# A change to a kernel

A Trainium2 kernel in Tile for eight cores. Each change is traced through the code before it is run; then its result is given, and at the end why.

## The inputs

From the reference program:

~~~python
kernel_name = 'mk_cond_resid_d2_seqx_r2_7f5997'
_drawn_inputs = setup_float32
def setup_float32(seed: int=0):
    np.random.seed(seed)
    _w = jnp.asarray
    def _rec_inputs():
        import jax
        import jax.numpy as jnp
        _rk = jax.random.key(0)
        x = -0.000125 + 0.9999 * jax.random.normal(jax.random.fold_in(_rk, 1), (8, 512, 512), jnp.float32)
        _lenS = 512 - jax.random.randint(jax.random.fold_in(_rk, 7), (8,), 0, max(1, 512 // 4) + 1, jnp.int32)
        _lenS2 = 512 - jax.random.randint(jax.random.fold_in(_rk, 8), (8,), 0, max(1, 512 // 4) + 1, jnp.int32)
        cond_1024 = 0.00513981 + 1.0024 * jax.random.normal(jax.random.fold_in(_rk, 11), (8, 512), jnp.float32)
        return (x, cond_1024)
    x, cond_1024 = _rec_inputs()
    def _L0_cond_setup():
        import jax, jax.numpy as jnp
        import numpy as np
        IN_FEATURES = 512
        OUT_FEATURES = 512
        BATCH = 32
        SEQ = 512
        EPS = 1e-08
        key = jax.random.key(0)
        k1, k2, k3 = jax.random.split(key, 3)
        Efou = jax.random.normal(k1, (BATCH, SEQ, IN_FEATURES), dtype=jnp.float32)
        y = jax.random.normal(k2, (BATCH, IN_FEATURES), dtype=jnp.float32)
        weight = jax.random.normal(k3, (IN_FEATURES, OUT_FEATURES), dtype=jnp.float32)
        return {'Efou': Efou, 'y': y, 'weight': weight}
    _L0_cond_all = _L0_cond_setup()
    _L0_cond_in = {k: v for k, v in _L0_cond_all.items() if k in ('weight',)}
    del _L0_cond_all
    def _L1_cond_setup():
        import jax, jax.numpy as jnp
        import numpy as np
        EPS = 1e-08
        key = jax.random.key(0)
        ks = jax.random.split(key, 8)
        B, S, D, H = (8, 1024, 512, 512)
        scale = 1.0 / np.sqrt(D)
        return {'input_seq': jax.random.normal(ks[0], (B, S, D), dtype=jnp.float32), 'initial_hidden': jax.random.normal(ks[1], (B, H), dtype=jnp.float32), 'W_f': jax.random.normal(ks[2], (H, D), dtype=jnp.float32) * scale, 'b_f': jnp.zeros((H,), dtype=jnp.float32), 'W_i': jax.random.normal(ks[3], (H, D), dtype=jnp.float32) * scale, 'b_i': jnp.zeros((H,), dtype=jnp.float32), 'W_h': jax.random.normal(ks[4], (H, D), dtype=jnp.float32) * scale, 'b_h': jnp.zeros((H,), dtype=jnp.float32)}
    _L1_cond_all = _L1_cond_setup()
    _L1_cond_in = {k: v for k, v in _L1_cond_all.items() if k in ('W_f', 'b_f', 'W_i', 'b_i', 'W_h', 'b_h')}
    del _L1_cond_all
    return {'x': x, 'cond_1024': cond_1024, 'L0_cond_weight': _L0_cond_in['weight'], 'L1_cond_W_f': _L1_cond_in['W_f'], 'L1_cond_b_f': _L1_cond_in['b_f'], 'L1_cond_W_i': _L1_cond_in['W_i'], 'L1_cond_b_i': _L1_cond_in['b_i'], 'L1_cond_W_h': _L1_cond_in['W_h'], 'L1_cond_b_h': _L1_cond_in['b_h']}
def setup_float32(seed=0):
    import zlib
    import numpy as np
    out = dict(_drawn_inputs(seed))
    spreads = {'L1_cond_b_f': (0.0, 0.8), 'L1_cond_b_i': (0.0, 0.8), 'L1_cond_b_h': (0.0, 0.8)}
    factors = {'L1_cond_W_f': 6.228, 'L1_cond_W_i': 7.557, 'L1_cond_W_h': 4.47}
    for name, (base, spread) in spreads.items():
        noise = np.random.default_rng([zlib.crc32(name.encode()), seed]).standard_normal(out[name].shape)
        drawn = base * np.exp(spread * noise) if base else spread * noise
        out[name] = jnp.asarray(drawn.astype(out[name].dtype))
    for name, factor in factors.items():
        out[name] = (out[name] * factor).astype(out[name].dtype)
    return out
def setup_inputs():
    return {k: jnp.asarray(v).astype(jnp.bfloat16) for k, v in setup_float32(0).items()}
~~~

## The kernel

This version passes the check below.

~~~python
import math
from concourse import mybir
import concourse.bass as bass
from concourse.libnrt import (
    PhysicalAddress,
    get_dma_mask_from_physical,
    logical_to_physical_core_id,
)
ACT = mybir.ActivationFunctionType
OP = mybir.AluOpType
ET = mybir.EngineType
BF = mybir.dt.bfloat16
F32 = mybir.dt.float32
F16 = mybir.dt.float16
GATES = ("L1_cond_W_f", "L1_cond_W_i", "L1_cond_W_h")
EPS = 1e-8
BIG = 1e23
SCALE = 2.0**-63
P = 128
S = 512
D = 512
HC = 256
NH = D // HC
CORES = 8
DIE = 4
NT = D // P
INV = (2, 3)
FIRST = range(7)
ORDER = (0, 2, 1, 3)
def input_shard_spec():
    b = ("core_a", "core_b", "hbm")
    gate = (("core_a", "core_b"), "hbm")
    return {"x": (b, None, None), "cond_1024": (b, None), **{w: gate for w in GATES}}
def _target(arm):
    base = arm.logical - arm.logical % CORES
    return [
        logical_to_physical_core_id(base + r, arm.node_id_4, trn_type="TRN2")
        for r in range(CORES)
    ]
def _sem(n, rank):
    return 11 + FIRST.index(n) if n in FIRST and rank >= DIE else 3 + n
def _engines(arm, phys, ranks):
    return sum(bin(get_dma_mask_from_physical(phys[r], phys[0])).count("1") for r in ranks)
def kernel(tc, ins, outs):
    nc = tc.nc
    out = outs[0]
    x, cond, W = ins["x"], ins["cond_1024"], ins["L0_cond_weight"]
    gate_w = [ins[w] for w in GATES]
    gate_b = [ins["L1_cond_b_f"], ins["L1_cond_b_i"], ins["L1_cond_b_h"]]
    V, A, G, T = nc.vector, nc.scalar, nc.gpsimd, nc.tensor
    with (
        tc.sbuf_pool(name="sb", bufs=1) as sb,
        tc.tile_pool(name="ps", bufs=1, space=bass.MemoryType.PSUM) as ps,
    ):
        def t(name, shape, dt=BF):
            return sb.tile(shape, dt, name=name)
        def bank(tag, bufs):
            def make(name, shape=(P, 512), dt=F32):
                return ps.tile(list(shape), dt, name=name, tag=tag, bufs=bufs)
            return make
        atile, gtile = bank("a", 4), bank("g", 4)
        crow = t("crow", [NT, P])
        cbn = t("cbn", [P, 3 * NT])
        gn = t("gn", [P, 3, 2 * P])
        xn = t("xn", [P, 4, D])
        wn = t("wn", [P, 4, D])
        xv = x[0].rearrange("(c p) i -> p c i", p=P)
        wv = W.rearrange("(k p) o -> p k o", p=P)
        nc.sync.dma_start(out=xn[:, 0:2], in_=xv[:, 0:2])
        nc.sync.dma_start(out=crow[:], in_=cond.rearrange("u (k q) -> (u k) q", q=P))
        nc.sync.dma_start(out=xn[:, 2:4], in_=xv[:, 2:4])
        nc.sync.dma_start(out=wn[:, 0:1], in_=wv[:, 0:1])
        for g in range(3):
            nc.sync.dma_start(out=gn[:, g], in_=gate_w[g][:, :])
        for ks in (slice(1, 2), slice(2, 4)):
            nc.sync.dma_start(out=wn[:, ks], in_=wv[:, ks])
        ident = t("ident", [P, P])
        ones = t("ones", [P, 512])
        epsc = t("epsc", [P, 1], F32)
        h0 = t("h0", [P, NT], F32)
        cb = t("cb", [P, 3 * NT], F32)
        nb = t("nb", [P, 3 * NT], F32)
        ys = t("ys", [P, NT], F32)
        mine = [t(f"mine{g}", [P, 2 * P]) for g in range(3)]
        every = [t(f"every{g}", [P, CORES, 2 * P]) for g in range(3)]
        xT = t("xT", [P, 4, S])
        ws = t("ws", [P, 4, D])
        wsq = t("wsq", [P, 4, D])
        dl = t("dl", [P, NT], F32)
        dd = t("dd", [P, NT], F32)
        x1T = t("x1T", [P, 4, S])
        x1m = t("x1m", [P, 2, S])
        dh0 = t("dh0", [P, NT, P])
        pieces = [(hh, st) for hh in range(NH) for st in range(4)]
        big = [t(f"big{n}", [P, CORES, HC]) for n in range(len(pieces))]
        res = [t(f"res{n}", [P, HC]) for n in range(len(pieces))]
        rT = [t(f"rT{st}", [P, D]) for st in range(4)]
        tri = [t(f"tri{hh}", [P, P]) for hh in range(NH)]
        low = t("low", [P, P])
        pre = [t(f"pre{hh}", [P, 2, S + 1], F32) for hh in range(NH)]
        ep = [t(f"ep{hh}", [P, 2, S]) for hh in range(NH)]
        H = [
            dict(
                ab=t(f"ab{n}", [P, 2, S], BF if n in INV else F32),
                q=t(f"q{n}", [P, S]),
                u=t(f"u{n}", [P, S]),
                w=t(f"w{n}", [P, S], F32),
                sF=t(f"sF{n}", [P, 2, S], F32),
                lgF=t(f"lgF{n}", [P, 2, S], F32),
                pre=pre[n // 2][:, n % 2],
                ar=t(f"ar{n}", [P, S], F32),
                ic=t(f"ic{n}", [P, S]),
                cc=t(f"cc{n}", [P, S]),
                er=t(f"er{n}", [P, S]),
                ep=ep[n // 2][:, n % 2],
                rn=t(f"rn{n}", [P, S]),
            )
            for n in range(NT)
        ]
        with (
            tc.collective(
                replica_groups=[list(range(CORES))],
                shared_outs=[b[:] for b in every + big],
                sems=3 + len(pieces) + len(FIRST) + 1,
            ) as cc,
            tc.manual_schedule(engines={ET.PE, ET.Activation, ET.DVE, ET.Pool}),
        ):
            A.preload_act_table_set("natural_log_exp_and_others")
            G.memset(ident[:], 0.0)
            G.affine_select(out=ident[:], in_=ident[:], compare_op=OP.not_equal, fill=1.0, base=0, pattern=[[-1, P]], channel_multiplier=1)
            for g in range(3):
                G.dma_start(out=cbn[:, g * NT : (g + 1) * NT], in_=gate_b[g].rearrange("(k q) -> q k", q=P))
            V.memset(ones[:], 1.0)
            V.memset(epsc[:], EPS)
            for n in range(NT):
                V.memset(H[n]["pre"][:, 0:1], 0.0)
            V.memset(low[:], SCALE)
            all_k = [ones, low]
            for hh in range(NH):
                G.affine_select(out=tri[hh][:], in_=all_k[hh][:, 0:P], compare_op=OP.is_ge, fill=0.0, base=0, pattern=[[1, P]], channel_multiplier=-1)
            warm = atile("warm")
            def warmup(n):
                for _ in range(n):
                    T.matmul(warm[:], ones[:, 0:P], ones[:], start=True, stop=True)
            xp = [gtile(f"xp{k}", (P, 512), BF) for k in range(4)]
            def x_half(k, cs):
                for c in cs:
                    T.transpose(xp[k][:, c * P : (c + 1) * P], xn[:, c, k * P : (k + 1) * P], ident[:])
            mp = []
            def g_turn(g, make):
                mp.append(make(f"mp{g}", (P, 2 * P), BF))
                for k in range(2):
                    T.transpose(mp[g][:, k * P : (k + 1) * P], gn[:, g, k * P : (k + 1) * P], ident[:])
            def share(g, eng):
                eng(mine[g][:], mp[g][:])
                cc.remote_dma_broadcast_einops(every[g][:], mine[g][:], remote_sem=cc.sems[g], repeat="R p f -> S p R f")
            def scaled(k):
                V.tensor_scalar(ws[:, k], wn[:, k], ys[:, k : k + 1], None, OP.mult)
            warmup(4)
            for k in range(4):
                x_half(k, (0, 1))
            ccp = atile("ccp", (P, NT), BF)
            T.transpose(ccp[:], crow[:], ident[0:NT, 0:NT])
            V.tensor_scalar(ys[:], ccp[:], 1.0 / math.sqrt(D), None, OP.mult)
            V.tensor_copy(h0[:], ccp[:])
            x_half(0, (2, 3))
            V.tensor_copy(xT[:, 0, :], xp[0][:])
            g_turn(0, atile)
            share(0, V.tensor_copy)
            for k in (1, 2, 3):
                x_half(k, (2, 3))
            A.activation(ws[:, 0], wn[:, 0], ACT.Identity, scale=ys[:, 0:1])
            V.tensor_copy(xT[:, 1, :], xp[1][:])
            A.copy(xT[:, 2, :], xp[2][:])
            scaled(1)
            A.activation(wsq[:, 1], wn[:, 1], ACT.Square, scale=ys[:, 1:2])
            G.tensor_tensor(wsq[:, 0], ws[:, 0], ws[:, 0], OP.mult)
            x1p = [atile(f"x1p{o}") for o in range(4)]
            def mix(k, o):
                T.matmul(x1p[o][:], ws[:, k, o * P : (o + 1) * P], xT[:, k, :], start=(k == 0), stop=(k == 3))
            for o in range(4):
                mix(0, o)
            g_turn(1, gtile)
            share(1, A.copy)
            A.copy(xT[:, 3, :], xp[3][:])
            for o in range(4):
                mix(1, o)
            for k in (2, 3):
                scaled(k)
            for k in (2, 3):
                V.tensor_tensor(wsq[:, k], ws[:, k], ws[:, k], OP.mult)
            mix(2, 0)
            vps = gtile("vps")
            for q in range(4):
                for v in range(4):
                    T.matmul(vps[:, v : v + 1], wsq[:, q, v * P : (v + 1) * P], ones[:, 0:1], start=(q == 0 and v == 0), stop=(q == 3 and v == 3))
            mix(3, 0)
            for o in (1, 2, 3):
                mix(2, o)
                mix(3, o)
            A.activation(dl[:], vps[:, 0:NT], ACT.Ln, bias=epsc[:])
            A.activation(dd[:], dl[:], ACT.Exp, scale=-0.5)
            for o in (1, 3):
                A.activation(x1m[:, o // 2], x1p[o][:], ACT.Identity, scale=dd[:, o : o + 1])
            G.tensor_tensor(x1T[:, 1], x1m[:, 0], xT[:, 1], OP.add)
            for o in (0, 2):
                V.scalar_tensor_tensor(x1T[:, o], x1p[o][:], dd[:, o : o + 1], xT[:, o], OP.mult, OP.add)
            def gate(p, g, n, ks):
                for k in ks:
                    w = every[g][:, 2 * n + k // 2, (k % 2) * P : (k % 2 + 1) * P]
                    T.matmul(p[:], w, x1T[:, k], start=(k == ORDER[0]), stop=(k == ORDER[-1]))
            def bias(g, n):
                return cb[:, g * NT + n : g * NT + n + 1]
            def sigmoid(p, g, n):
                A.activation(H[n]["ab"][:, g], p[:], ACT.Sigmoid, bias=bias(g, n))
            def sums(n):
                h = H[n]
                V.scalar_tensor_tensor(h["sF"][:, 0], h["ab"][:, 0], EPS, h["ab"][:, 1], OP.add, OP.add)
                V.scalar_tensor_tensor(h["sF"][:, 1], h["sF"][:, 0], EPS, h["ab"][:, 0], OP.mult, OP.add)
            def exps(p, g, n):
                A.activation(H[n]["ab"][:, g], p[:], ACT.Exp, scale=-1.0, bias=nb[:, g * NT + n : g * NT + n + 1])
            def invert(n):
                ab = H[n]["ab"][:]
                V.tensor_scalar(ab, ab, BIG, 1.0, OP.min, OP.add)
            def widen(n):
                V.tensor_scalar(H[n]["u"][:], H[n]["ab"][:, 1], EPS, 1.0, OP.mult, OP.add)
            def product(n):
                V.tensor_tensor(H[n]["q"][:], H[n]["ab"][:, 0], H[n]["u"][:], OP.mult)
            def scale_b(n):
                G.tensor_scalar(H[n]["w"][:], H[n]["ab"][:, 1], 1.0 / EPS, 0.0, OP.mult, OP.add)
            def sum_b(n):
                H[n]["s"] = gtile(f"s{n}")
                T.matmul(H[n]["s"][:], ident[:], H[n]["ab"][:, 1], start=True, stop=False)
            def sum_q(n):
                T.matmul(H[n]["s"][:], ident[:], H[n]["q"][:], start=False, stop=True)
            def sum_F(n):
                G.tensor_tensor(H[n]["sF"][:, 1], H[n]["q"][:], H[n]["w"][:], OP.add)
            def log_s(n):
                A.activation(H[n]["lgF"][:, 0], H[n]["s"][:], ACT.Ln, scale=SCALE)
            def log_F(n):
                A.activation(H[n]["lgF"][:, 1], H[n]["sF"][:, 1], ACT.Ln, scale=EPS * SCALE)
            def logs(n):
                h = H[n]
                A.activation(h["lgF"][:], h["sF"][:], ACT.Ln)
            def prefix(n):
                h = H[n]
                V.tensor_tensor_scan(h["pre"][:, 1:], h["lgF"][:, 1], h["lgF"][:, 0], 0.0, OP.add, OP.subtract)
            def cand(n):
                h = H[n]
                cp = atile(f"cp{n}")
                gate(cp, 2, n, ORDER)
                return cp
            def cand_dve(n, cp, lo=0, hi=S):
                h = H[n]
                V.scalar_tensor_tensor(h["ic"][:, lo:hi], cp[:, lo:hi], bias(2, n), h["ab"][:, 0 if n in INV else 1, lo:hi], OP.add, OP.mult)
            def cand_act(n, cp, lo=0, hi=S):
                A.activation(H[n]["cc"][:, lo:hi], cp[:, lo:hi], ACT.Identity, bias=bias(2, n))
            def cand_pool(n, lo=0, hi=S):
                h = H[n]
                G.tensor_tensor(h["ic"][:, lo:hi], h["cc"][:, lo:hi], h["ab"][:, 0, lo:hi], OP.mult)
            def argument(n, eng, lo=0, hi=S):
                h = H[n]
                eng.tensor_tensor(h["ar"][:, lo:hi], h["pre"][:, lo:hi], h["lgF"][:, 0, lo:hi], OP.add)
            def decay(n, lo=0, hi=S):
                h = H[n]
                A.activation(h["er"][:, lo:hi], h["ar"][:, lo:hi], ACT.Exp, scale=-1.0, bias=h["pre"][:, S : S + 1])
            def weigh(n, lo=0, hi=S):
                h = H[n]
                V.tensor_tensor(h["rn"][:, lo:hi], h["ic"][:, lo:hi], h["er"][:, lo:hi], OP.mult)
            def carry(hh, lo=0, hi=S):
                A.activation(ep[hh][:, :, lo:hi], pre[hh][:, :, 1 + lo : 1 + hi], ACT.Exp)
            ops = {}
            def base(hh, st):
                op = ops[hh, st] = gtile(f"op{hh}{st}", (P, HC))
                for ht in range(2):
                    T.matmul(op[:, ht * P : (ht + 1) * P], x1T[:, 2 * hh + ht, st * P : (st + 1) * P], ident[:], start=(ht == 0), stop=False)
            def carried(hh, st, stop=False):
                op = ops[hh, st]
                for ht in range(2):
                    n = 2 * hh + ht
                    T.matmul(op[:, ht * P : (ht + 1) * P], H[n]["ep"][:, st * P : (st + 1) * P], dh0[:, n], start=False, stop=(stop and ht == 1))
            def head(hh, st):
                base(hh, st)
                carried(hh, st)
            def tail(hh, st, *ks):
                for k in ks or range(st + 1):
                    T.matmul(ops[hh, st][:], (tri[hh] if k == st else all_k[hh])[:, 0:P], rT[k][:, hh * HC : (hh + 1) * HC], start=False, stop=(k == st))
            def send(n):
                for arm in tc.SwitchCoreId([ET.Pool], n=512):
                    if arm.logical % CORES == 0:
                        continue
                    phys = _target(arm)
                    to = PhysicalAddress.from_phys(phys[0], node_id=arm.node_id_4)
                    rank = arm.logical % CORES
                    cc.remote_dma(
                        big[n][:, rank],
                        res[n][:],
                        remote_sem=cc.sems[_sem(n, rank)],
                        local_sem=cc.sems[-1],
                        pid=to.pnc,
                        routing_id=to.rid,
                        dma_engine_mask=get_dma_mask_from_physical(int(arm) % 128, phys[0]),
                    )
                    if n == len(pieces) - 1:
                        cc.wait_inc(
                            cc.sems[-1],
                            len(pieces) * _engines(arm, phys, [rank]),
                            acquire_for_writing=[r[:] for r in res],
                            block_collective=True,
                        )
            rt = {}
            def banks(hh, *groups):
                for sts in groups:
                    bank = atile(f"rt{hh}{sts[0]}", (P, len(sts), HC), BF)
                    for j, st in enumerate(sts):
                        rt[hh, st] = bank[:, j]
            def turn(hh, *sts):
                for ht in range(2):
                    for st in sts:
                        T.transpose(rt[hh, st][:, ht * P : (ht + 1) * P], H[2 * hh + ht]["rn"][:, st * P : (st + 1) * P], ident[:])
            def turned(hh, st, evac):
                evac(rT[st][:, hh * HC : (hh + 1) * HC], rt[hh, st])
            def piece(hh, st, eng):
                n = 4 * hh + st
                eng(res[n][:], ops[hh, st][:])
                send(n)
            def gates(n, fn):
                gp = [gtile(f"gp{n}{g}") for g in range(2)]
                for g in range(2):
                    gate(gp[g], g, n, ORDER)
                    if fn:
                        fn(gp[g], g, n)
                return gp
            gp = [gtile(f"gp0{g}") for g in range(2)]
            for g in range(2):
                cc.wait_inc(cc.sems[g], 16, acquire=[every[g][:]])
                gate(gp[g], g, 0, ORDER[:1])
            g_turn(2, gtile)
            share(2, V.tensor_copy)
            cc.wait_inc(cc.sems[2], 16, acquire=[every[2][:]])
            V.tensor_tensor(x1T[:, 3], x1m[:, 1], xT[:, 3], OP.add)
            for k in ORDER[1:]:
                for g in range(2):
                    gate(gp[g], g, 0, [k])
            V.tensor_copy(cb[:], cbn[:])
            V.tensor_scalar(nb[:], cbn[:], -1.0, None, OP.mult)
            for n in range(NT):
                V.tensor_scalar(dh0[:, n], ident[:], h0[:, n : n + 1], None, OP.mult)
            A.preload_act_table_set("sigmoid_and_others")
            kept = []
            def keep_warm(n):
                kept.append(gtile(f"keep{len(kept)}"))
                for _ in range(n):
                    T.matmul(kept[-1][:], ones[:, 0:P], ones[:], start=True, stop=True)
            for g in range(2):
                sigmoid(gp[g], g, 0)
            sums(0)
            gates(1, sigmoid)
            sums(1)
            A.preload_act_table_set("natural_log_exp_and_others")
            cps = [cand(0)]
            cand_dve(0, cps[0])
            gp = {n: gates(n, None) for n in INV}
            cps += [cand(n) for n in (1, 2)]
            logs(0)
            logs(1)
            prefix(0)
            argument(0, G)
            prefix(1)
            argument(1, G)
            for n in INV:
                for g in range(2):
                    exps(gp[n][g], g, n)
            one, two, three, four, rest = (0, P), (P, 2 * P), (2 * P, 3 * P), (3 * P, S), (2 * P, S)
            copy = V.tensor_copy
            invert(2)
            scale_b(2)
            widen(2)
            product(2)
            sum_F(2)
            sum_b(2)
            decay(0)
            decay(1, *one)
            cand_dve(1, cps[1])
            for n in range(2):
                weigh(n, *one)
            carry(0, *one)
            banks(0, (0, 1), (2, 3))
            turn(0, 0)
            head(0, 0)
            sum_q(2)
            decay(1, P, S)
            carry(0, *two)
            carry(0, *three)
            invert(3)
            scale_b(3)
            turned(0, 0, copy)
            tail(0, 0)
            sum_b(3)
            widen(3)
            for n in range(2):
                weigh(n, P, S)
            piece(0, 0, A.copy)
            product(3)
            sum_F(3)
            turn(0, 1, 2, 3)
            sum_q(3)
            for st in (1, 2, 3):
                turned(0, st, copy)
            log_s(2)
            log_F(2)
            head(0, 1)
            tail(0, 1)
            log_s(3)
            prefix(2)
            head(0, 2)
            tail(0, 2)
            cps.append(cand(3))
            base(0, 3)
            tail(0, 3, 0, 1, 2)
            piece(0, 1, A.copy)
            log_F(3)
            piece(0, 2, A.copy)
            carry(0, *four)
            carried(0, 3)
            tail(0, 3, 3)
            argument(2, G, *one)
            cand_act(2, cps[2], *one)
            cand_pool(2, *one)
            decay(2, *one)
            prefix(3)
            carry(1, *one)
            argument(2, G, *two)
            argument(2, G, *rest)
            argument(3, V, *one)
            cand_dve(3, cps[3], *one)
            decay(3, *one)
            piece(0, 3, A.copy)
            for n in INV:
                weigh(n, *one)
            banks(1, (0,))
            keep_warm(2)
            turn(1, 0)
            head(1, 0)
            keep_warm(1)
            argument(3, V, *two)
            turned(1, 0, copy)
            cand_dve(3, cps[3], *two)
            tail(1, 0)
            cand_act(2, cps[2], P, S)
            cand_pool(2, *two)
            cand_pool(2, *rest)
            keep_warm(1)
            decay(2, *two)
            decay(3, *two)
            for n in INV:
                weigh(n, *two)
            piece(1, 0, A.copy)
            carry(1, *two)
            banks(1, (1,), (2,), (3,))
            turn(1, 1)
            head(1, 1)
            tail(1, 1, 0)
            argument(3, V, *rest)
            turned(1, 1, copy)
            tail(1, 1, 1)
            decay(2, *rest)
            cand_dve(3, cps[3], *rest)
            decay(3, *rest)
            piece(1, 1, A.copy)
            for n in INV:
                weigh(n, *rest)
            carry(1, *rest)
            turn(1, 2, 3)
            turned(1, 2, copy)
            turned(1, 3, A.copy)
            for st in (2, 3):
                head(1, st)
                tail(1, st)
            piece(1, 2, A.copy)
            piece(1, 3, copy)
            for arm in tc.SwitchCoreId([ET.Pool, ET.SP], n=512):
                if arm.logical % CORES:
                    continue
                phys = _target(arm)
                for n, (hh, st) in enumerate(pieces):
                    view = out[:, st * P : (st + 1) * P, hh * HC : (hh + 1) * HC].rearrange("b p o -> p b o")
                    nc.sync.dma_start(out=view[:, 0], in_=res[n][:])
                    for ranks in (range(1, DIE), range(DIE, CORES)) if n in FIRST else (range(1, CORES),):
                        lo, hi = ranks[0], ranks[-1] + 1
                        cc.wait_inc(cc.sems[_sem(n, lo)], _engines(arm, phys, ranks), acquire=[big[n][:, lo:hi]])
                        nc.sync.dma_start(out=view[:, lo:hi], in_=big[n][:, lo:hi])
~~~

## The check

Each version is built for the chip and then run in the instruction-level simulator with its race detector on. The run must end, and the outputs must be finite and agree with the reference within bounds. A version can fail by a data race, a semaphore race, a deadlock, NaN or inf, wrong values, a read of memory that it has not written, or a refusal by the build. The simulator fills memory that was never written with NaN and refuses most reads of bytes that still belong to an earlier tile. Tile gives a tile its slot at its first write; tiles of one tag take their slots in the order in which the code first writes them, while other ready work may be reordered; a deadlock over slots is found when the kernel is built.

## Change 1, to the kernel above

~~~diff
--- before.py
+++ after.py
@@ -74,6 +74,8 @@
             nc.sync.dma_start(out=gn[:, g], in_=gate_w[g][:, :])
         for ks in (slice(1, 2), slice(2, 4)):
             nc.sync.dma_start(out=wn[:, ks], in_=wv[:, ks])
+        for g in range(3):
+            nc.sync.dma_start(out=cbn[:, g * NT : (g + 1) * NT], in_=gate_b[g].rearrange("(k q) -> q k", q=P))
         ident = t("ident", [P, P])
         ones = t("ones", [P, 512])
         epsc = t("epsc", [P, 1], F32)
@@ -128,8 +130,6 @@
             A.preload_act_table_set("natural_log_exp_and_others")
             G.memset(ident[:], 0.0)
             G.affine_select(out=ident[:], in_=ident[:], compare_op=OP.not_equal, fill=1.0, base=0, pattern=[[-1, P]], channel_multiplier=1)
-            for g in range(3):
-                G.dma_start(out=cbn[:, g * NT : (g + 1) * NT], in_=gate_b[g].rearrange("(k q) -> q k", q=P))
             V.memset(ones[:], 1.0)
             V.memset(epsc[:], EPS)
             for n in range(NT):
@@ -242,9 +242,10 @@
             def logs(n):
                 h = H[n]
                 A.activation(h["lgF"][:], h["sF"][:], ACT.Ln)
-            def prefix(n):
-                h = H[n]
-                V.tensor_tensor_scan(h["pre"][:, 1:], h["lgF"][:, 1], h["lgF"][:, 0], 0.0, OP.add, OP.subtract)
+            def prefix(n, lo=0, hi=S):
+                h = H[n]
+                first = h["pre"][:, lo : lo + 1] if lo else 0.0
+                V.tensor_tensor_scan(h["pre"][:, 1 + lo : 1 + hi], h["lgF"][:, 1, lo:hi], h["lgF"][:, 0, lo:hi], first, OP.add, OP.subtract)
             def cand(n):
                 h = H[n]
                 cp = atile(f"cp{n}")
@@ -404,13 +405,14 @@
             product(3)
             sum_F(3)
             turn(0, 1, 2, 3)
+            head(0, 1)
+            tail(0, 1)
             sum_q(3)
             for st in (1, 2, 3):
                 turned(0, st, copy)
             log_s(2)
             log_F(2)
-            head(0, 1)
-            tail(0, 1)
+            piece(0, 1, A.copy)
             log_s(3)
             prefix(2)
             head(0, 2)
@@ -418,7 +420,6 @@
             cps.append(cand(3))
             base(0, 3)
             tail(0, 3, 0, 1, 2)
-            piece(0, 1, A.copy)
             log_F(3)
             piece(0, 2, A.copy)
             carry(0, *four)
@@ -426,15 +427,16 @@
             tail(0, 3, 3)
             argument(2, G, *one)
             cand_act(2, cps[2], *one)
+            prefix(3, 0, 2 * P)
+            argument(3, G, *one)
             cand_pool(2, *one)
             decay(2, *one)
-            prefix(3)
-            carry(1, *one)
+            prefix(3, 2 * P, S)
             argument(2, G, *two)
             argument(2, G, *rest)
-            argument(3, V, *one)
             cand_dve(3, cps[3], *one)
             decay(3, *one)
+            carry(1, *one)
             piece(0, 3, A.copy)
             for n in INV:
                 weigh(n, *one)
@@ -471,12 +473,16 @@
             for n in INV:
                 weigh(n, *rest)
             carry(1, *rest)
+            for st in (2, 3):
+                base(1, st)
+                tail(1, st, 0, 1)
             turn(1, 2, 3)
             turned(1, 2, copy)
             turned(1, 3, A.copy)
             for st in (2, 3):
-                head(1, st)
-                tail(1, st)
+                carried(1, st)
+            tail(1, 2, 2)
+            tail(1, 3, 2, 3)
             piece(1, 2, A.copy)
             piece(1, 3, copy)
             for arm in tc.SwitchCoreId([ET.Pool, ET.SP], n=512):
~~~

### Trace

1. The hunks in order.
- Hunks 1 and 2: the three loads of `cbn` move from the Pool queue to the SP queue, placed after the last `wn` load. Same tile, same column slices `0:4`, `4:8`, `8:12`.
- Hunk 3: `prefix` gains `lo, hi`; for `lo > 0` the scan's initial value is the column `pre[:, lo:lo+1]`.
- Hunk 4: `head(0, 1)` and `tail(0, 1)` move up, ahead of `sum_q(3)` and the loop `turned(0, st, copy)`; `piece(0, 1, A.copy)` moves to just after `log_F(2)`. Touches `op01` (tag "g"), `rT[0]`, `rT[1]`, `res[1]`, `big[1]`.
- Hunk 5: the old place of `piece(0, 1, A.copy)` goes.
- Hunk 6: `prefix(3)` splits into `0:256` and `256:512`; `argument(3, *one)` goes from VectorE to Pool; `carry(1, *one)` moves after `decay(3, *one)`.
- Hunk 7: for `st` 2 and 3, `base` and the tails for k = 0, 1 run before `turn(1, 2, 3)`; `carried` and the remaining tails run after.

2. Hunks 1 and 2. `cbn` is `[P, 12]` in BF and the inputs arrive as bfloat16, so the DMA does no cast, which the Trainium skill ties to the GpSimd queue. The runs are one element each, 512 elements per load, far below the per-engine descriptor limit. First reader: `V.tensor_copy(cb[:], cbn[:])`, much later in the code; it depends on all three loads through the tile. `nb` reads `cbn` too. Only the issuing queue differs, and the reader's waits come from the tile, so nothing is lost.

3. Hunk 3 with hunk 6. `prefix(0)`, `prefix(1)` and `prefix(2)` use `lo=0, hi=S`: output `pre[:, 1:513]`, inputs `0:512`, initial 0.0, as the removed lines had. `prefix(3, 0, 256)` writes `pre` columns 1 to 256. `prefix(3, 256, 512)` takes `pre[:, 256:257]`, the last column of the first call, and writes 257 to 512. Is the seed right? Column 256 holds the sum over inputs 0 to 255, exactly what input 256 must add to. It is an F32 `[P, 1]` operand in SBUF starting at partition 0, as are both tensor inputs, so the quadrants agree. The two scans are a read-after-write on VectorE, with other instructions of other engines between; the column is inside one tile and is tracked by it.

4. The readers in hunk 6. `argument(3, G, *one)` reads `pre` columns 0 to 127 and `lgF[:, 0, 0:128]`. Column 0 comes from `V.memset(H[n]["pre"][:, 0:1], 0.0)`, the others from the first half scan, `lgF[:, 0]` from `log_s(3)`. All operands are in SBUF, so Pool may take them. `decay(3, *one)` has bias `pre[:, 512:513]`, written by `prefix(3, 256, 512)`, which precedes it in the code. `carry(1, *one)` reads columns 1 to 128 of both halves of `pre[1]`; its consumer `head(1, 0)` still comes later. No cycle: Pool's `argument(3, *one)` waits only for VectorE's first scan, and VectorE does not wait for Pool there before that scan.

5. Hunk 4, slots first. First writes of tag "g" run ..., `gp20`, `gp21`, `gp30`, `gp31`, `s2`, `op00`, `s3`, `op01`. With four slots, `op01` inherits from `gp31`, whose reader `exps(gp[n][g], g, n)` stands earlier on ScalarE. `s3` is in the middle of its group (`sum_b(3)` done, `sum_q(3)` pending) while `op01` opens, but in another bank, so the `first_mm` of `base(0, 1)` does not clear the bits of `s3`. No slot problem follows.

6. Hunk 4, operands of `head(0, 1)`. `base` reads `x1T[:, 0]` and `x1T[:, 1]`, and `carried` reads `ep` columns 128 to 255 for n = 0 and 1; `carry(0, *two)` wrote them earlier. `dh0` is long written. These hold.

7. Hunk 4, operands of `tail(0, 1)`. With no `ks`, `for k in ks or range(st + 1)` gives k = 0 and k = 1.
- k = 0: `all_k[0][:, 0:P]` is `ones`, and `rT[0][:, 0:256]` was written by `turned(0, 0, copy)`, before `tail(0, 0)`.
- k = 1: `tri[0]` and `rT[1][:, 0:256]`, with `stop=True`.

Who writes `rT[1][:, 0:256]`? The only writer of these columns is `evac(rT[st][:, hh * HC : (hh + 1) * HC], rt[hh, st])` called with hh = 0, st = 1. That call is in `for st in (1, 2, 3): turned(0, st, copy)`. In the new text the sequence is `turn(0, 1, 2, 3)`, `head(0, 1)`, `tail(0, 1)`, `sum_q(3)`, then that loop. The read is traced before the write.

8. Could something else cover it? `turn(0, 1, 2, 3)` only fills the PSUM views `rt[0, 1]` and the like; it does not touch `rT`. `rT[1]` is a tile of the pool with `bufs=1`, made once by `t(f"rT{st}", [P, D])`, with no memset and no DMA anywhere in the printed code. The only other write is `turned(1, 1, copy)`, columns 256 to 511, much later. Dependencies follow the order in which instructions are traced, so the later VectorE copy becomes a write that waits for the matmul's read, not the reverse. In the old text `tail(0, 1)` stood after the loop and had the true dependency. PE here is a manually scheduled engine, so the matmul is not moved behind `sum_q(3)` either.

9. Consequence. The k = 1 matmul has `rT[1][:, 0:256]` as moving operand while those bytes have never been written on any core. Memory never written holds NaN, and the product would be accumulated into `op01`, then copied by `piece(0, 1, A.copy)` and sent. The read comes first and happens on every schedule; a NaN in the output would be its later symptom.

10. Remaining places. `piece(0, 1)` still follows `tail(0, 1)` and precedes `piece(0, 2)`, so the order of sends is the same. In hunk 7, `base(1, 2)` and `base(1, 3)` open separate slots. The g sequence ends `keep0`, `op10`, `keep1`, `keep2`, `op11`, `op12`, `op13`: `op10` is released by the earlier `piece(1, 0, A.copy)`, and `keep1` has no reader. The early tails use k = 0 and 1, whose columns 256 to 511 come from `turned(1, 0, copy)` and `turned(1, 1, copy)`, both earlier. `tail(1, 2, 2)` and `tail(1, 3, 2, 3)` run after their `turned` calls, and each ends with `stop` at k = st. Here the split keeps each `turned` ahead of its reader; hunk 4 does not.

11. Weighing. One fault was found, and it is certain: in hunk 4 `tail(0, 1)` reads `rT[1][:, 0:256]` before `turned(0, 1, copy)` writes it. Wrong order in the code means no semaphore holds the matmul back. The forecast is a read of memory never written; NaN downstream is only the second way the same fault could show.

Verdict before the run: it reads memory that it has not written, or goes out of bounds (chance of passing: 3 in 100).

### Result

The version read memory that it had not written, or went out of bounds.

~~~text
concourse.bass_interp.WorkerFailure: Worker process crashed during simulation: 1 (exit code 1), 2 (exit code 1), 3 (exit code 1), 4 (exit code 1), 5 (exit code 1), 6 (exit code 1), 7 (exit code 1), 8 (exit code 1)
Worker 1 raised RuntimeError: Attempt to read data for sbuf tensor rT1_155 (id: 49) accessed memory that's uninitialized
(The other workers' errors are in this exception's `raised`, and on stderr.)
~~~

## Trying a fix

Step 7 found it: the message's `rT1_155` is `rT[1]`, read by the k = 1 matmul of `tail(0, 1)` before `turned(0, 1, copy)`. Workers 1 to 8 crash. Only that matmul must follow the copy; `head(0, 1)` and k = 0 may stay early.

~~~diff
--- before.py
+++ after.py
@@ -407,8 +407,9 @@
             turn(0, 1, 2, 3)
             head(0, 1)
-            tail(0, 1)
+            tail(0, 1, 0)
             sum_q(3)
             for st in (1, 2, 3):
                 turned(0, st, copy)
+            tail(0, 1, 1)
             log_s(2)
             log_F(2)
~~~

The k = 1 matmul now stands after `turned(0, 1, copy)` and waits for it, while k = 0 needs only `rT[0]`. The group in `op01` stays open across `sum_q(3)`, which writes another bank, and its stop remains at k = 1. Slot order is unchanged. The early tails of hunk 7 read columns already copied. What remains is a second fault that the crash hid, perhaps in the split scan or the moved sends. Chance of passing: 90 in 100.

The patched version passed the check.

The run confirms the order of copy and k = 1 matmul in simulation; the patched version was not run on a chip. It cures the fault and adds no excess order: `head(0, 1)` and the k = 0 matmul stay early. It gives up only the early place of k = 1, now behind `sum_q(3)`. The split scan, the moved loads and hunk 7 passed together; no run tested them singly.

## Why change 1 failed

The deciding rule comes from the code together with how Tile tracks dependencies in traced order. A copy written later becomes a write that waits for the matmul's read, so no semaphore makes the matmul wait for the data. Before the change, the loop of `turned(0, st, copy)` stood ahead of `tail(0, 1)`, which gave the matmul a true dependency on the copy.

A chip would be harmed too (not run): the matmul would add products of whatever SBUF held to `op01`, and `piece(0, 1, A.copy)` would copy them to `res[1]`, which core 0 stores and the other cores send.

The trace in hindsight. The forecast was right, and steps 7 to 9 decided it. Step 4 is false in one clause: "waits only for VectorE's first scan" omits `lgF[:, 0]`, which `log_s(3)` writes on ScalarE and `argument` reads. Its "VectorE does not wait for Pool there before that scan" holds only for direct waits, because there is a wait through ScalarE: the scan reads `lgF[:, 1]` from `log_F(3)`, fed by Pool's `sum_F(3)`. There is still no cycle, since `sum_F(3)` precedes `argument(3, G, *one)` in the code. The slot chain of step 5 recounts correctly. The patched version keeps the split scan, the moved loads and the split tails and passed in simulation, which settles those doubts for the check.

To carry over. When an instruction or a group is moved earlier under Tile, expand any default loop range and check, for each operand slice, that the write filling it stands above the new place; a write that stands later in the code is ordered after the read.
